# A change to a kernel

A Trainium2 kernel in raw Bass. Each change is traced through the code before it is run; then its result is given, and at the end why.

## The inputs

From the reference program:

~~~python
kernel_name = 'mk_seq_preln_d1_jaxref_r8_1cd66c'
~~~

The reference program's inputs, by name, type and shape:

~~~text
L0_attn_x: float32 [16, 256, 128]
L0_attn_Wq: float32 [8, 128, 128]
L0_attn_bq: float32 [8, 128]
L0_attn_Wk: float32 [8, 128, 128]
L0_attn_bk: float32 [8, 128]
L0_attn_Wv: float32 [8, 128, 128]
L0_attn_bv: float32 [8, 128]
L0_attn_Wo: float32 [8, 128, 128]
L0_attn_bo: float32 [8, 128]
L0_attn_g1: float32 [8, 128]
L0_attn_be1: float32 [8, 128]
L0_attn_g2: float32 [8, 128]
L0_attn_be2: float32 [8, 128]
L0_attn_W1: float32 [8, 128, 512]
L0_attn_c1: float32 [8, 512]
L0_attn_W2: float32 [8, 512, 128]
L0_attn_c2: float32 [8, 128]
L0_attn_gf: float32 [128]
L0_attn_bef: float32 [128]
L0_ffn_gamma: float32 [128]
L0_ffn_beta: float32 [128]
L0_ffn_router_w: float32 [8, 128]
L0_ffn_W1: float32 [8, 128, 512]
L0_ffn_W2: float32 [8, 512, 128]
~~~

## The kernel

This version passes the check below. Parts that the changes do not touch are left out, as marked.

~~~python
from contextlib import ExitStack
import numpy as np
import concourse.bass as bass
from concourse import mybir
F32 = mybir.dt.float32
F32R = mybir.dt.float32r
ALU = mybir.AluOpType
ACT = mybir.ActivationFunctionType
AX = mybir.AxisListType
P = 128
LAYERS = 8
EXPERTS = 8
HEADS, HEAD = 16, 8
FF = 4
HALVES = 8
T = 4
N = T * P
SLOTS = HALVES // 2
QKV = 3 * P
NORMS = 4 + 3 * HALVES
EPS = 1e-5
DEN_EPS = 1e-6
INV_TEMP = 1.0 / 1.5
KVW = P + HEADS
VW = P + 2
C_GIN, C_BIN = 0, 8
C_G1, C_B1 = 16, 24
C_BQ = 32
C_C1 = 40
C_GAMMA, C_BETA = 72, 73
C_END = 74
ROWS = 8
R_GIN, R_BIN, R_BO = 0, 1, 2
R_G1, R_B1, R_C2 = 3, 4, 5
R_BK = 6
def wait(eng, sem, count):
    if not isinstance(count, int) or count > 0:
        eng.wait_ge(sem, count)
def wait_apart(eng, sem, count, passed):
    wait(eng, sem, count)
    if not isinstance(count, int):
        eng.sem_inc(passed, 1)
def upto(l, s, h, per=1, base=0):
    return l * (HALVES * per) + per * (2 * s + h + 1 + base)
def build(nc, x, rows, cols, wqkv, wo, w1, w2, router, out):
    ctx = ExitStack()
    with ctx:
        def sb(name, shape, dt=F32):
            return ctx.enter_context(nc.sbuf_tensor(name, shape, dt))
        def sem(name):
            return ctx.enter_context(nc.semaphore(name))
        bank = [ctx.enter_context(nc.psum_tensor("ps01", [P, 2, 512], F32)),
                ctx.enter_context(nc.psum_tensor("ps23", [P, 2, 512], F32)),
                ctx.enter_context(nc.psum_tensor("ps45", [P, 2, 512], F32)),
                ctx.enter_context(nc.psum_tensor("ps67", [P, 2, 512], F32))]
        def ps(b):
            return bank[b // 2][:, b % 2, :]
# ... lines 58 to 158 left out
        def first_norm(u):
            return hid[u % 2][:, u // 2, :].rearrange("p (t n) -> p t n", t=T)
        LAST = LAYERS - 1
        w1_set = [next_w1, this_w1]
        w2_set = [other_w2, this_w2]
        def final_set(k, u):
            return 4 + k * HALVES + u
        def token_major(x):
            return x[:, :].rearrange("p (t n) -> p t n", t=T)
        def outer_rows(u):
            return (ek[0][:, :, :], ek[1][:, :, :], token_major(eq[0]), token_major(eq[1]))[u % 4]
        def expert_rows(u):
            return (att[0][:, :, :], att[1][:, :, :], token_major(qt[0]), token_major(qt[1]))[u % 4]
        START_BANK = (4, 5, 6, 7, 6, 7, 4, 5)
        block = ctx.enter_context(nc.Block())
        @block.sync
        def _(sp):
            def load_raw(l):
                if not isinstance(l, int) or l > 0:
                    wait_apart(sp, qkv_scaled, l * 8, sp_passed)
                    wait_apart(sp, w1_scaled, l * 8, sp_passed)
                    wait_apart(sp, bias_mm, l * 8, sp_passed)
                sp.dma_start(raw_qkv[:, :], wqkv[bass.ds(l, 1)].rearrange("l p n -> (l p) n")).then_inc(raw_in, 16)
                sp.dma_start(raw_w1[:, :], w1[bass.ds(l, 1)].rearrange("l p n -> (l p) n")).then_inc(raw_in, 16)
            def set_qkv(l):
                wait_apart(sp, qkv_split, l * 8 + 8, sp_passed)
                wait_apart(sp, kvp_mm, upto(l, -1, 1), sp_passed)
                sp.dma_start(this_qkv[:, :, :].bitcast(F32), next_qkv[:, :, :].bitcast(F32)).then_inc(qkv_in, 16)
            def set_wo(l):
                wait_apart(sp, wo_mm, upto(l, -1, 1), sp_passed)
                sp.dma_start(this_wo[:, :], wo[bass.ds(l, 1)].rearrange("l p n -> (l p) n")).then_inc(wo_in, 16)
            def set_w1(l):
                wait_apart(sp, w1_split, l * 8 + 8, sp_passed)
                wait_apart(sp, w1_mm, upto(l, -1, 1, per=FF), sp_passed)
                sp.dma_start(this_w1[:, :, :].bitcast(F32), next_w1[:, :, :].bitcast(F32)).then_inc(w1_in, 16)
            def set_w2(l):
                wait_apart(sp, w2_mm, upto(l, -1, 1), sp_passed)
                sp.dma_start(this_w2[:, :, :],
                             w2[bass.ds(l, 1)].rearrange("l (c p) n -> (l p) c n", p=P)).then_inc(w2_in, 16)
            def load_rows(l):
                wait_apart(sp, rows_summed, l * 8, sp_passed)
                sp.dma_start(row[:, bass.ds(l, 1)].rearrange("p l r n -> p (l r n)"),
                             rows[bass.ds(l, 1)].rearrange("l n -> (l n)").partition_broadcast(P)).then_inc(row_in, 16)
# ... lines 202 to 221 left out
            with sp.Fori(1, LAST) as l:
                layer(l)
            layer(LAST, last=True)
            for e in range(EXPERTS):
                if e == 0:
# ... lines 227 to 243 left out
        def _(pool):
# ... lines 245 to 283 left out
            def split_qkv(l):
                wait_apart(pool, qkv_scaled, l * 8 + 8, pool_passed)
                wait_apart(pool, qkv_in, l * 16, pool_passed)
                g.tensor_scalar(next_qkv[:, 0, :], scaled_qkv[:, :], 1.0, 0.0, ALU.mult, ALU.add).then_inc(qkv_split, 4)
                wait_apart(pool, qkv_split, l * 8 + 4, pool_passed)
                g.tensor_tensor(next_qkv[:, 1, :], scaled_qkv[:, :], next_qkv[:, 0, :].bitcast(F32),
                                ALU.subtract).then_inc(qkv_split, 4)
            def scale_w1(l):
                wait_apart(pool, raw_in, l * 32 + 32, pool_passed)
                wait_apart(pool, w1_split, l * 8, pool_passed)
                g.tensor_copy(gain1[:, :], col[:, bass.ds(l + C_G1, 1)]).then_inc(gain1_done, 8)
                wait_apart(pool, gain1_done, l * 8 + 8, pool_passed)
                g.tensor_scalar(scaled_w1[:, :], raw_w1[:, :], gain1[:, :], 0.0,
                                ALU.mult, ALU.add).then_inc(w1_scaled, 8)
            def hi_w1(l):
                wait_apart(pool, w1_scaled, l * 8 + 8, pool_passed)
                wait_apart(pool, w1_in, l * 16, pool_passed)
                g.tensor_scalar(next_w1[:, 0, :], scaled_w1[:, :], 1.0, 0.0, ALU.mult, ALU.add).then_inc(w1_split, 4)
            def lo_w1(l):
                wait_apart(pool, w1_split, l * 8 + 4, pool_passed)
                g.tensor_tensor(next_w1[:, 1, :], scaled_w1[:, :], next_w1[:, 0, :].bitcast(F32),
                                ALU.subtract).then_inc(w1_split, 4)
# ... lines 306 to 314 left out
            def inv_std1(l, s, h):
                inv_std(h, mv1_done, var1_done, pow1_done, rstd1_done, upto(l, s, h), x1_done, upto(l, s - 1, h))
            def inv_std2(l, s, h):
                inv_std(2 + h, mv2_done, var2_done, pow2_done, rstd2_done, upto(l, s, h, base=8),
                        x2_done, upto(l, s - 1, h, base=8))
            def rows_of(kind, l):
                return row[:, bass.ds(l, 1), kind, :].to_broadcast([P, T, P])
# ... lines 322 to 328 left out
            def resid_f(l, s, h, lw):
                wait_apart(pool, x1_done, upto(l, s, h), pool_passed)
                wait_apart(pool, s2_done, upto(l, s - 1, h), pool_passed)
                g.tensor_tensor(res_f[h][:, :, :], s1[h][:, :, :], rows_of(R_G1, lw), ALU.mult).then_inc(resf_mul, 1)
                wait_apart(pool, resf_mul, upto(l, s, h), pool_passed)
                g.tensor_tensor(res_f[h][:, :, :], res_f[h][:, :, :], rows_of(R_B1, lw), ALU.add).then_inc(resf_done, 1)
            def resid_a(l, s, h, lw):
                scale_resid(l, s, h, lw)
                offset_resid(l, s, h, lw)
            def scale_resid(l, s, h, lw):
                u = (2 * s + h) % HALVES
                wait_apart(pool, x2_done, upto(l, s, h, base=8), pool_passed)
                wait_apart(pool, s1_done, upto(l, s, h), pool_passed)
                g.tensor_tensor(res_a[:, u], s2[h][:, :, :], rows_of(R_GIN, lw), ALU.mult).then_inc(resa_mul, 1)
            def offset_resid(l, s, h, lw):
                u = (2 * s + h) % HALVES
                wait_apart(pool, resa_mul, upto(l, s, h), pool_passed)
                g.tensor_tensor(res_a[:, u], res_a[:, u], rows_of(R_BIN, lw), ALU.add).then_inc(resa_done, 1)
            def prep_router():
# ... lines 348 to 355 left out
                g.tensor_scalar(boff[:, :], ones[:, :], col[:, C_BETA:C_BETA + 1], 0.0, ALU.mult, ALU.add).then_inc(r_prep, 1)
            def prep_expert(e, until_scaled=None):
                dst = w1_set[e % 2]
                if until_scaled is not False:
                    wait(pool, raw_in, 32 * LAYERS + 16 * (e + 1))
                    wait(pool, w1_split, LAYERS * 8)
                    wait(pool, e_split, 2 * e)
                    g.tensor_scalar(scaled_w1[:, :], raw_w1[:, :], col[:, C_GAMMA:C_GAMMA + 1], 0.0,
                                    ALU.mult, ALU.add).then_inc(e_scaled, 1)
                if until_scaled:
                    return
                wait(pool, e_scaled, e + 1)
                if e == 0:
                    wait(pool, w1_in, LAYERS * 16)
                elif e == 1:
                    wait(pool, w1_mm, upto(LAST, SLOTS - 1, 1, per=FF))
                else:
                    wait(pool, up_mm[e % 2], FF * HALVES * (e // 2))
                g.tensor_scalar(dst[:, 0, :], scaled_w1[:, :], 1.0, 0.0, ALU.mult, ALU.add).then_inc(e_split, 1)
                wait(pool, e_split, 2 * e + 1)
                g.tensor_tensor(dst[:, 1, :], scaled_w1[:, :], dst[:, 0, :].bitcast(F32),
                                ALU.subtract).then_inc(e_split, 1)
            def start(u):
                inv_std(2 + u, mv2_done, var2_done, pow2_done, rstd2_done, u + 1)
            def start_resid(u):
                pool.wait_ge(x2_done, u + 1)
                g.tensor_tensor(res_a[:, u], first_norm(u), rows_of(R_BIN, 0), ALU.add).then_inc(resa_done, 1)
            start(0)
            start(1)
            pool.wait_ge(col_in, 16)
            scale_qkv(0)
            split_qkv(0)
            start(2)
            start(3)
            scale_w1(0)
            for u in range(4, HALVES):
                start(u)
            hi_w1(0)
            lo_w1(0)
            sum_rows(0)
            wait(pool, rows_summed, 8)
            for u in range(HALVES):
                start_resid(u)
            def final_inv(k, u):
                i = final_set(k, u)
                pool.wait_ge(f_mv[k], u + 1)
                if k > 0:
                    g.tensor_scalar(shift[i][:, :], mv[i][:, :, 0], -1.0, 0.0, ALU.mult, ALU.add)
                g.tensor_scalar(var[i][:, :], mv[i][:, :, 1], 1.0, EPS, ALU.mult, ALU.add).then_inc(f_var[k], 1)
                pool.wait_ge(f_var[k], u + 1)
                g.tensor_tensor(rstd[i][:, :], var[i][:, :], neg_half[:, :],
                                ALU.pow).then_inc(f_pow[k] if k > 0 else f_rstd[k], 1)
                if k > 0:
                    pool.wait_ge(f_pow[k], u + 1)
                    g.tensor_tensor(shift[i][:, :], shift[i][:, :], rstd[i][:, :], ALU.mult).then_inc(f_rstd[k], 1)
            def offset_input(u):
                g.tensor_tensor(x_all[:, u], x_all[:, u], row[:, LAYERS, R_B1:R_B1 + 1, :].to_broadcast([P, T, P]),
                                ALU.add).then_inc(f_offset, 1)
            def slot(l, s, first, last):
                p1, p2 = not first or s >= 1, not first or s >= 2
                lw1 = l if s >= 1 else l - 1
                lw2 = l if s >= 2 else l - 1
                if p1:
                    inv_std1(l, s - 1, 0)
                    inv_std1(l, s - 1, 1)
                    resid_f(l, s - 1, 0, lw1)
                    resid_f(l, s - 1, 1, lw1)
                if s == 1:
                    if not last:
                        scale_qkv(l + 1)
                    else:
                        prep_router()
                elif s == 2:
                    if not last:
                        scale_w1(l + 1)
                    else:
                        prep_expert(0, until_scaled=True)
                elif s == 3 and not last:
                    lo_w1(l + 1)
                if p2:
                    inv_std2(l, s - 2, 0)
                    scale_resid(l, s - 2, 0, lw2 + 1)
                    inv_std2(l, s - 2, 1)
                    offset_resid(l, s - 2, 0, lw2 + 1)
                    resid_a(l, s - 2, 1, lw2 + 1)
                if s == 0:
                    sum_rows(l + 1)
                elif s == 1:
                    wait_apart(pool, rows_summed, l * 8 + 16, pool_passed)
                    if not last:
                        split_qkv(l + 1)
                elif s == 2:
                    if not last:
                        hi_w1(l + 1)
                    else:
                        prep_expert(0, until_scaled=False)
                if last and s >= 1:
                    offset_input(s - 1)
                if last and s == 3:
                    final_inv(0, 0)
                    final_inv(0, 1)
                    prep_expert(1, until_scaled=True)
            for s in range(SLOTS):
                slot(0, s, True, False)
            with pool.Fori(1, LAST) as l:
                for s in range(SLOTS):
                    slot(l, s, False, False)
            for s in range(SLOTS):
                slot(LAST, s, False, True)
            def start_output(u):
                pool.wait_ge(f_norm[1], u + 1)
                g.tensor_tensor(res_a[:, u], x_all[:, u], outer_rows(u), ALU.add).then_inc(acc_done, 1)
            inv_std1(LAST, 3, 0)
            inv_std1(LAST, 3, 1)
            final_inv(1, 0)
            resid_f(LAST, 3, 0, LAST)
            inv_std2(LAST, 2, 0)
            final_inv(2, 0)
            final_inv(1, 1)
            scale_resid(LAST, 2, 0, LAYERS)
            resid_f(LAST, 3, 1, LAST)
            prep_expert(1, until_scaled=False)
            final_inv(2, 1)
            final_inv(0, 2)
            inv_std2(LAST, 2, 1)
            offset_resid(LAST, 2, 0, LAYERS)
            resid_a(LAST, 2, 1, LAYERS)
            final_inv(1, 2)
            start_output(0)
            start_output(1)
            inv_std2(LAST, 3, 0)
            inv_std2(LAST, 3, 1)
            final_inv(2, 2)
            offset_input(3)
            final_inv(0, 3)
            resid_a(LAST, 3, 0, LAYERS)
            resid_a(LAST, 3, 1, LAYERS)
            start_output(2)
            for u in range(HALVES):
                if 1 <= u and u + 3 < HALVES:
                    offset_input(u + 3)
                    final_inv(0, u + 3)
                if u + 3 < HALVES:
                    final_inv(1, u + 3)
                    final_inv(2, u + 3)
                    start_output(u + 3)
                if u == 3:
                    prep_expert(2, until_scaled=True)
            prep_expert(2, until_scaled=False)
            for e in range(3, EXPERTS):
                prep_expert(e)
        @block.scalar
        def _(act):
            a = nc.scalar
            def load_table(func, column, loaded, count):
                wait(act, loaded, count)
                a.activation(warm[:, column:column + 1], ones[:, 0:1], func).then_inc(loaded, 1)
            def phi_q(l, s, h):
                if s == 0 and h == 0:
                    wait(act, bias_done, l * 8 + 8)
                wait(act, q_mm, upto(l, s, h))
                wait_apart(act, qt_done, upto(l, s - 1, h), act_passed)
                a.activation(eq[h][:, :], ps(3 * h), ACT.Relu, bias=bq_neg[:, bass.ds(l, 1)], scale=-1.0).then_inc(q_rel, 1)
                wait(act, q_rel, upto(l, s, h))
                a.activation(eq[h][:, :], eq[h][:, :], ACT.Exp, scale=-1.0).then_inc(q_exp, 1)
            def phi_k(l, s, h):
                wait(act, kt_done, upto(l, s, h))
                wait(act, k_done, upto(l, s - 1, h))
                a.activation(ek[h][:, :, :], kt[h][:, :, :], ACT.Relu, scale=-1.0).then_inc(k_rel, 1)
                wait(act, k_rel, upto(l, s, h))
                a.activation(ek[h][:, :, :], ek[h][:, :, :], ACT.Exp, scale=-1.0).then_inc(k_exp, 1)
            def split_x1(l, s, h):
                wait(act, t1_mm, upto(l, s, h))
                wait(act, w1_mm, upto(l, s - 1, h, per=FF))
                a.activation(x1_hi[h][:, :], ps(7 if h == 0 else 0), ACT.Copy).then_inc(x1_hi_done, 1)
            def gelu(l, s, h, lw):
                if isinstance(l, int) and l == 0:
                    wait(act, resa_done, HALVES)
                for c in range(FF):
                    if c == 0:
                        wait(act, w2_mm, upto(l, s - 1, h))
                    wait_apart(act, w1_mm, upto(l, s, h, per=FF) - (FF - 1 - c), act_passed)
                    a.activation(hid[h][:, c, :], ps(3 + h + c), ACT.Gelu,
                                 bias=col[:, bass.ds(lw * FF + (C_C1 + c), 1)]).then_inc(hid_done, 1)
            def copy_att(l, s, h):
                wait(act, attt_mm, upto(l, s, h))
                wait(act, wo_mm, upto(l, s - 1, h))
                a.activation(att_t[h][:, :], ps(2 * h), ACT.Copy).then_inc(attt_sb, 1)
            def split_xt(l, s, h, b=None):
                u = (2 * s + h) % HALVES
                wait(act, t2_mm, upto(l, s, h, base=8))
                wait(act, kvp_mm, upto(l, s, h))
                a.activation(xt_hi[:, u], ps(4 + h if b is None else b), ACT.Copy).then_inc(xt_hi_done, 1)
            def scale_rows(i, src, dst, tile_sem):
                for t in range(T):
                    ins = a.activation(dst[:, t, :], src[:, t, :], ACT.Identity, bias=shift[i][:, t:t + 1],
                                       scale=rstd[i][:, t:t + 1])
                ins.then_inc(tile_sem, 1)
            def norm1(l, s, h):
                wait(act, rstd1_done, upto(l, s, h))
                scale_rows(h, s1[h], s1[h], x1_done)
            def norm2(l, s, h):
                wait(act, rstd2_done, upto(l, s, h, base=8))
                scale_rows(2 + h, s2[h], s2[h], x2_done)
            def start(u):
                act.wait_ge(rstd2_done, u + 1)
                scale_rows(2 + u, x_all[:, u], first_norm(u), x2_done)
            def start_split(u):
                split_xt(-1, u // 2, u % 2, b=START_BANK[u])
            start(0)
            start(1)
            start_split(0)
            start_split(1)
            start(2)
            start(3)
            def slot(l, s, first, last):
                p1, p2 = not first or s >= 1, not first or s >= 2
                lw = l if s >= 1 else l - 1
                phi_q(l, s, 0)
                phi_k(l, s, 0)
                if p1:
                    norm1(l, s - 1, 0)
                phi_q(l, s, 1)
                if p1:
                    split_x1(l, s - 1, 0)
                    norm1(l, s - 1, 1)
                phi_k(l, s, 1)
                if first and s == 0:
                    start_split(2)
                    start_split(3)
                    for u in range(4, HALVES):
                        start(u)
                    start_split(4)
                    start_split(5)
                if p1:
                    split_x1(l, s - 1, 1)
                    load_table(ACT.Gelu, 0, gelu_table, l * SLOTS + (s - 1))
                    gelu(l, s - 1, 0, lw)
                if p2:
                    norm2(l, s - 2, 0)
                if p1:
                    gelu(l, s - 1, 1, lw)
                copy_att(l, s, 0)
                copy_att(l, s, 1)
                if p2:
                    if not (last and s >= 2):
                        split_xt(l, s - 2, 0)
                    norm2(l, s - 2, 1)
                    if not (last and s >= 2):
                        split_xt(l, s - 2, 1)
                if first and s == 0:
                    start_split(6)
                    start_split(7)
                load_table(ACT.Exp, 1, exp_table, l * SLOTS + s)
            act.wait_ge(const_done, 1)
            for s in range(SLOTS):
                slot(0, s, True, False)
            with act.Fori(1, LAST) as l:
                for s in range(SLOTS):
                    slot(l, s, False, False)
            for s in range(SLOTS):
                slot(LAST, s, False, True)
            def sum_norm(u):
                act.wait_ge(f_rstd[1], u + 1)
                wait(act, acc_done, u - 3)
                wait(act, f_mv[2], u - 3)
                scale_rows(final_set(1, u), x_all[:, u], outer_rows(u), f_norm[1])
            def expert_norm(u):
                act.wait_ge(f_rstd[2], u + 1)
                act.wait_ge(f_norm[1], u + 1)
                wait(act, ft_mm, u - 3)
                scale_rows(final_set(2, u), outer_rows(u), expert_rows(u), f_norm[2])
            def split_rows(u):
                act.wait_ge(ft_mm, u + 1)
                a.activation(xt_hi[:, u], ps(7), ACT.Copy).then_inc(xn_hi, 1)
            def silu(r, k, u, buf):
                for c in range(FF):
                    wait_apart(act, up_mm[k], r * (FF * HALVES) + (FF * u + c + 1), act_passed)
                    a.activation(hid[buf][:, c, :], ps(c), ACT.Silu,
                                 bias=e_bias[:, bass.ds(r * 2 + k, 1), c]).then_inc(up_done[k], 1)
            norm1(LAST, 3, 0)
            norm1(LAST, 3, 1)
            split_x1(LAST, 3, 0)
            split_x1(LAST, 3, 1)
            sum_norm(0)
            gelu(LAST, 3, 0, LAST)
            norm2(LAST, 2, 0)
            gelu(LAST, 3, 1, LAST)
            expert_norm(0)
            sum_norm(1)
            split_rows(0)
            expert_norm(1)
            norm2(LAST, 2, 1)
            def exponentials(p):
                act.wait_ge(r_sub, p + 1)
                a.activation(ex[:, :, :], ex[:, :, :], ACT.Exp, scale=INV_TEMP).then_inc(r_ex, 1)
            act.wait_ge(eb_done, 1)
            wait(act, w2_mm, upto(LAST, 3, 1))
            silu(0, 0, 0, 0)
            split_rows(1)
            act.wait_ge(eb_done, 2)
            silu(0, 1, 0, 1)
            sum_norm(2)
            norm2(LAST, 3, 0)
            norm2(LAST, 3, 1)
            exponentials(0)
            expert_norm(2)
            act.wait_ge(down_mm[0], 1)
            silu(0, 0, 1, 0)
            split_rows(2)
            sum_norm(3)
            act.wait_ge(down_mm[1], 1)
            silu(0, 1, 1, 1)
            expert_norm(3)
            split_rows(3)
            sum_norm(4)
            for u in range(2, HALVES):
                if u % 2 == 0:
                    exponentials(u // 2)
                if u + 2 < HALVES:
                    expert_norm(u + 2)
                act.wait_ge(down_mm[0], u)
                silu(0, 0, u, 0)
                act.wait_ge(down_mm[1], u)
                silu(0, 1, u, 1)
                if u + 2 < HALVES:
                    split_rows(u + 2)
                if u + 3 < HALVES:
                    sum_norm(u + 3)
            def silu_sweep(r, k):
                wait(act, eb_done, r * 2 + (k + 1))
                before = (lambda n: r * HALVES + (n - HALVES)) if k == 0 else (lambda n: r * HALVES + n)
                for u in range(HALVES):
                    if u == 0 and k == 0:
                        wait(act, down_mm[0], r * HALVES)
                    if u < 2:
                        wait(act, down_mm[1 - k], before(HALVES - 1 + u))
                    else:
                        wait(act, down_mm[k], r * HALVES + (u - 1))
                    silu(r, k, u, u % 2)
            with act.Fori(1, EXPERTS // 2) as r:
                silu_sweep(r, 0)
                silu_sweep(r, 1)
        @block.vector
        def _(dve):
            d = nc.vector
            stats = [0]
            def moments(i, src, stats, mvs, count):
                for t in range(T):
                    ins = d.bn_stats(stat[i][:, t, :], src[:, t, :])
                ins.then_inc(stats, 1)
                wait_apart(dve, stats, count, dve_passed)
                for t in range(T):
                    ins = d.bn_aggr(mv[i][:, t, :], stat[i][:, t, :])
                ins.then_inc(mvs, 1)
            def keys_values(l, s, h):
                wait(dve, kvp_mm, upto(l, s, h))
                wait(dve, kvm_mm, upto(l, s - 1, h))
                for half in two:
                    b = (1, 4)[h] + half
                    src = ps(b).rearrange("p (t n) -> p t n", t=2)
                    bias = row[:, bass.ds(l, 1), R_BK:R_BK + 2, :]
                    ins = d.tensor_tensor(kt[h][:, 2 * half:2 * half + 2, :], src[:, :, 0:P],
                                          bias[:, 0, 0:1, :].to_broadcast([P, 2, P]), ALU.add)
                ins.then_inc(kt_done, 1)
                for half in two:
                    b = (1, 4)[h] + half
                    src = ps(b).rearrange("p (t n) -> p t n", t=2)
                    bias = row[:, bass.ds(l, 1), R_BK:R_BK + 2, :]
                    ins = d.tensor_tensor(v[h][:, 2 * half:2 * half + 2, 0:P], src[:, :, P:2 * P],
                                          bias[:, 0, 1:2, :].to_broadcast([P, 2, P]), ALU.add)
                ins.then_inc(v_done, 1)
            def queries(l, s, h):
                wait(dve, q_exp, upto(l, s, h))
                wait(dve, att_mm, upto(l, s - 1, h))
                d.scalar_tensor_tensor(out=qt[h][:, :], in0=ps(3 * h), scalar=bq_one[:, bass.ds(l, 1)],
                                       in1=eq[h][:, :], op0=ALU.add, op1=ALU.max).then_inc(qt_done, 1)
            def keys(l, s, h):
                wait(dve, k_exp, upto(l, s, h))
                d.scalar_tensor_tensor(out=kt[h][:, :, :], in0=kt[h][:, :, :], scalar=1.0,
                                       in1=ek[h][:, :, :], op0=ALU.add, op1=ALU.max).then_inc(k_done, 1)
            def mask_kv(l, s, h):
                wait(dve, kvm_mm, upto(l, s, h))
                wait(dve, att_mm, upto(l, s - 1, h))
                src = ps(1 + h).rearrange("p (q n) -> p q n", q=2)
                d.tensor_tensor(kv[h][:, :, 0:P], src[:, :, 0:P],
                                mask[:, 0:P].unsqueeze(1).to_broadcast([P, 2, P]), ALU.mult)
                for q in two:
                    ins = d.tensor_scalar(kv[h][:, q, P:KVW], mask[:, P:KVW], src[:, q, P:P + 1], None, ALU.mult)
                ins.then_inc(kv_done, 1)
            def attend(l, s, h):
                wait(dve, att_mm, upto(l, s, h))
                wait(dve, attt_mm, upto(l, s - 1, h))
                src = bank[h][:, :, 0:2 * KVW].rearrange("p b (t n) -> p b t n", t=2)
                d.tensor_scalar(den[h][:, :, :].rearrange("p (b t) c -> p b t c", b=2), src[:, :, :, P:KVW], DEN_EPS, None,
                                ALU.add).then_inc(den_done, 1)
                wait(dve, den_done, upto(l, s, h))
                d.reciprocal(rec[h][:, :, :], den[h][:, :, :]).then_inc(rec_done, 1)
                wait(dve, rec_done, upto(l, s, h))
                for b in two:
                    ins = d.tensor_tensor(
                        att[h][:, 2 * b:2 * b + 2, :].rearrange("p t (a c) -> p t a c", c=HEAD),
                        src[:, b, :, 0:P].rearrange("p t (a c) -> p t a c", c=HEAD),
                        rec[h][:, 2 * b:2 * b + 2, :].unsqueeze(3).to_broadcast([P, 2, HEADS, HEAD]), ALU.mult)
# ... lines 760 to 768 left out
            def moments1(l, s, h):
                wait(dve, s1_done, upto(l, s, h))
                wait(dve, rstd1_done, upto(l, s - 1, h))
                moments(h, s1[h], stat1_done, mv1_done, upto(l, s, h))
            def lo_x1(l, s, h):
                wait(dve, x1_hi_done, upto(l, s, h))
                wait(dve, w1_mm, upto(l, s - 1, h, per=FF))
                d.tensor_tensor(x1_lo[h][:, :], ps(7 if h == 0 else 0), x1_hi[h][:, :].bitcast(F32),
                                ALU.subtract).then_inc(x1_lo_done, 1)
            def add_res2(l, s, h, lastl=False):
                wait(dve, w2_mm, upto(l, s, h))
                wait(dve, resf_done, upto(l, s, h))
                if not (lastl and s >= 1):
                    wait(dve, t2_mm, upto(l, s - 1, h, base=8))
                wait(dve, resa_mul, upto(l, s - 1, h))
                d.tensor_tensor(s2[h][:, :, :], ps(3 if h == 0 else 6).rearrange("p (t n) -> p t n", t=T),
                                res_f[h][:, :, :], ALU.add).then_inc(s2_done, 1)
            def moments2(l, s, h):
                wait(dve, s2_done, upto(l, s, h))
                wait(dve, rstd2_done, upto(l, s - 1, h, base=8))
                moments(2 + h, s2[h], stat2_done, mv2_done, upto(l, s, h, base=8))
            def lo_xt(l, s, h, b=None):
                u = (2 * s + h) % HALVES
                wait(dve, xt_hi_done, upto(l, s, h, base=8))
                d.tensor_tensor(xt_lo[:, u], ps(4 + h if b is None else b), xt_hi[:, u].bitcast(F32), ALU.subtract).then_inc(xt_lo_done, 1)
# ... lines 794 to 806 left out
            def start(u):
                dve.wait_ge(x_in[u], 16)
                moments(2 + u, x_all[:, u], stat2_done, mv2_done, u + 1)
            def start_lo(u):
                lo_xt(-1, u // 2, u % 2, b=START_BANK[u])
# ... lines 812 to 818 left out
            def final_moments(k, u, src):
# ... lines 820 to 827 left out
                ins.then_inc(f_mv[k], 1)
            def stack_moments(u):
                wait(dve, resa_done, upto(LAST, 0, u, base=8))
                final_moments(0, u, res_a[:, u])
            def slot(l, s, first, last):
                p1, p2 = not first or s >= 1, not first or s >= 2
                if s == 0:
                    wait(dve, bias_done, l * 8 + 8)
                if p1:
                    moments1(l, s - 1, 0)
                keys_values(l, s, 0)
                if p1:
                    moments1(l, s - 1, 1)
                queries(l, s, 0)
                keys(l, s, 0)
                keys_values(l, s, 1)
                queries(l, s, 1)
                if p1:
                    lo_x1(l, s - 1, 0)
                if p2:
                    add_res2(l, s - 2, 1, last)
                mask_kv(l, s, 0)
                keys(l, s, 1)
                if p2:
                    moments2(l, s - 2, 0)
                if p1:
                    lo_x1(l, s - 1, 1)
                if first and s == 0:
                    start_lo(2)
                    start_lo(3)
                mask_kv(l, s, 1)
                attend(l, s, 0)
                attend(l, s, 1)
                if first and s == 0:
                    start_lo(4)
                    start_lo(5)
                if p2:
                    moments2(l, s - 2, 1)
                if last and s == 3:
                    stack_moments(0)
                    stack_moments(1)
                if p2 and not (last and s >= 2):
                    lo_xt(l, s - 2, 0)
                if p1:
                    add_res2(l, s - 1, 0, last)
                add_res1(l, s, 0)
                add_res1(l, s, 1)
                if first and s == 0:
                    start_lo(6)
                    start_lo(7)
                if p2 and not (last and s >= 2):
                    lo_xt(l, s - 2, 1)
                if s == 2 and not last:
                    biases(l + 1)
                if s == 2 and last:
                    dve.wait_ge(eb_mm, 1)
                    d.tensor_copy(r_bias[:, :], ps(1)[:, 0:EXPERTS]).then_inc(rb_done, 1)
                    d.tensor_copy(e_bias[:, 0, :], ps(1)[:, 260:260 + FF]).then_inc(eb_done, 1)
            for s in range(SLOTS):
                slot(0, s, True, False)
            with dve.Fori(1, LAST) as l:
                for s in range(SLOTS):
                    slot(l, s, False, False)
            for s in range(SLOTS):
                slot(LAST, s, False, True)
            def outer_residual(u):
                i = final_set(0, u)
                dve.wait_ge(f_rstd[0], u + 1)
                dve.wait_ge(f_offset, u + 1)
                y = kt[u % 2]
                for t in range(T):
                    ins = d.scalar_tensor_tensor(out=y[:, t, :], in0=res_a[:, u, t, :], scalar=mv[i][:, t, 0:1],
                                                 in1=row[:, LAYERS, R_G1, :], op0=ALU.subtract, op1=ALU.mult)
                ins.then_inc(f_gain, 1)
                dve.wait_ge(f_gain, u + 1)
                for t in range(T):
                    ins = d.scalar_tensor_tensor(out=x_all[:, u, t, :], in0=y[:, t, :], scalar=rstd[i][:, t:t + 1],
                                                 in1=x_all[:, u, t, :], op0=ALU.mult, op1=ALU.add)
                ins.then_inc(f_sum, 1)
                dve.wait_ge(f_sum, u + 1)
                final_moments(1, u, x_all[:, u])
            def expert_moments(u):
                dve.wait_ge(f_norm[1], u + 1)
                final_moments(2, u, outer_rows(u))
            def lo_rows(u):
                dve.wait_ge(xn_hi, u + 1)
                d.tensor_tensor(xt_lo[:, u], ps(7), xt_hi[:, u].bitcast(F32), ALU.subtract).then_inc(xn_lo, 1)
            steps = [0]
            def link(ins):
                steps[0] += 1
                ins.then_inc(r_step, 1)
                dve.wait_ge(r_step, steps[0])
            def logits(p):
                dve.wait_ge(r_mm, p + 1)
                link(d.tensor_tensor(ex[:, :, :], ps(6)[:, 0:2 * T * EXPERTS].rearrange("p (t e) -> p t e", t=2 * T),
                                     r_bias[:, :].unsqueeze(1).to_broadcast([P, 2 * T, EXPERTS]), ALU.add))
                link(d.tensor_reduce(mx[:, :], ex[:, :, :], AX.X, ALU.max))
                d.tensor_tensor(ex[:, :, :], ex[:, :, :], mx[:, :].unsqueeze(2).to_broadcast([P, 2 * T, EXPERTS]),
                                ALU.subtract).then_inc(r_sub, 1)
            def over_experts(x):
                return x[:, :].unsqueeze(2).to_broadcast([P, 2 * T, EXPERTS])
            def choose(src, k):
                link(d.tensor_reduce(mx[:, :], src[:, :, :], AX.X, ALU.max))
                link(d.tensor_tensor(key[:, :, :], src[:, :, :], over_experts(mx), ALU.is_equal))
                link(d.tensor_tensor(key[:, :, :], key[:, :, :],
                                     order[:, :].unsqueeze(1).to_broadcast([P, 2 * T, EXPERTS]), ALU.mult))
                link(d.tensor_reduce(mx[:, :], key[:, :, :], AX.X, ALU.max))
                link(d.tensor_tensor(best[k][:, :, :], key[:, :, :], over_experts(mx), ALU.is_equal))
            def routing(p):
                dve.wait_ge(r_ex, p + 1)
                choose(ex, 0)
                link(d.scalar_tensor_tensor(out=rest[:, :, :], in0=best[0][:, :, :], scalar=-2.0, in1=ex[:, :, :],
                                            op0=ALU.mult, op1=ALU.add))
                choose(rest, 1)
                d.tensor_reduce(total[:, :], ex[:, :, :], AX.X, ALU.add)
                link(d.tensor_tensor(best[0][:, :, :], best[0][:, :, :], best[1][:, :, :], ALU.add))
                link(d.reciprocal(total[:, :], total[:, :]))
                link(d.tensor_tensor(best[0][:, :, :], best[0][:, :, :], ex[:, :, :], ALU.mult))
                d.tensor_tensor(gate[:, :, 2 * T * p:2 * T * p + 2 * T].rearrange("p e t -> p t e"), best[0][:, :, :],
                                over_experts(total), ALU.mult).then_inc(gate_done, 1)
            def combine(r, k, u, b):
                wait(dve, down_mm[k], r * HALVES + (u + 1))
                for t in range(T):
                    ins = d.scalar_tensor_tensor(
                        out=res_a[:, u, t, :], in0=ps(b)[:, t * P:(t + 1) * P],
                        scalar=gate[:, bass.ds(r * 2 + k, 1), T * u + t], in1=res_a[:, u, t, :],
                        op0=ALU.mult, op1=ALU.add)
                ins.then_inc(comb[k], 1)
            moments1(LAST, 3, 0)
            moments1(LAST, 3, 1)
            add_res2(LAST, 2, 1, True)
            outer_residual(0)
            lo_x1(LAST, 3, 0)
            lo_x1(LAST, 3, 1)
            moments2(LAST, 2, 0)
            expert_moments(0)
            outer_residual(1)
            add_res2(LAST, 3, 0, True)
            stack_moments(2)
            expert_moments(1)
            moments2(LAST, 2, 1)
            lo_rows(0)
            outer_residual(2)
            dve.wait_ge(eb_mm, 2)
            d.tensor_copy(e_bias[:, 1, :], ps(5)[:, 0:FF]).then_inc(eb_done, 1)
            lo_rows(1)
            moments2(LAST, 3, 0)
            add_res2(LAST, 3, 1, True)
            moments2(LAST, 3, 1)
            expert_moments(2)
            stack_moments(3)
            def weigh(k, u):
                if k == 0:
                    dve.wait_ge(gate_done, u // 2 + 1)
                    dve.wait_ge(acc_done, u + 1)
                else:
                    dve.wait_ge(comb[0], u + 1)
                combine(0, k, u, 4 + k)
            logits(0)
            outer_residual(3)
            routing(0)
            weigh(0, 0)
            stack_moments(4)
            weigh(1, 0)
            lo_rows(2)
            expert_moments(3)
            outer_residual(4)
            stack_moments(5)
            expert_moments(4)
            lo_rows(3)
            weigh(0, 1)
            for u in range(2, HALVES):
                if u % 2 == 0:
                    logits(u // 2)
                if u + 4 < HALVES:
                    stack_moments(u + 4)
                if u % 2 == 0:
                    routing(u // 2)
                weigh(1, u - 1)
                if u + 3 < HALVES:
                    outer_residual(u + 3)
                if u + 2 < HALVES:
                    lo_rows(u + 2)
                if u + 3 < HALVES:
                    expert_moments(u + 3)
                if u == HALVES - 1:
                    dve.wait_ge(eb_mm, 3)
                    d.tensor_copy(e_bias[:, 2, :], ps(7)[:, 0:FF]).then_inc(eb_done, 1)
                weigh(0, u)
            dve.wait_ge(comb[0], HALVES)
            combine(0, 1, HALVES - 1, 5)
            def combine_sweep(r, k, last=False):
                for u in range(HALVES):
                    if u == 0:
                        wait(dve, comb[1 - k], r * HALVES + (HALVES if k == 1 else 0))
                    combine(r, k, u, 4 + u % 2)
                    if u == 3 and not last:
                        wait(dve, eb_mm, r * 2 + (k + 2))
                        d.tensor_copy(e_bias[:, bass.ds(r * 2 + (k + 1), 1), :],
                                      ps(7)[:, 0:FF].unsqueeze(1)).then_inc(eb_done, 1)
            with dve.Fori(1, EXPERTS // 2 - 1) as r:
                combine_sweep(r, 0)
                combine_sweep(r, 1)
            combine_sweep(EXPERTS // 2 - 1, 0)
            combine_sweep(EXPERTS // 2 - 1, 1, last=True)
        @block.tensor
        def _(pe):
            t_ = nc.tensor
            def three(out_, a_hi, a_lo, b_hi, b_lo):
                t_.matmul(out_, a_hi, b_hi, start=True, stop=False)
                t_.matmul(out_, a_hi, b_lo, start=False, stop=False)
                return t_.matmul(out_, a_lo, b_hi, start=False, stop=True)
            def project(l, s, h, first, last):
                u = (2 * s + h) % HALVES
                if s == 0 and h == 0:
                    wait(pe, qkv_in, l * 16 + 16)
                wait(pe, xt_lo_done, upto(l, s, h))
                if h == 1:
                    wait(pe, s2_done, upto(l, s - 2, 0))
                three(ps(3 * h), this_qkv[:, 0, 0:P], this_qkv[:, 1, 0:P], xt_hi[:, u], xt_lo[:, u]).then_inc(q_mm, 1)
                if h == 1 and not (last and s == 3):
                    wait(pe, xt_lo_done, (2 if s == 0 else HALVES) if first and s < 3 else upto(l, s - 3, 1, base=8))
                elif h == 0 and ((s == 3 and not last) or (first and s == 0)):
                    wait(pe, bias_done, l * 8 + (16 if s == 3 else 8))
                elif h == 0 and s == 3:
                    wait(pe, eb_done, 1)
                for t in range(T):
                    b = ps((1, 4)[h] + t // 2)[:, (t % 2) * 256:(t % 2) * 256 + 256]
                    tile = slice(t * P, (t + 1) * P)
                    ins = three(b, xt_hi[:, u, tile], xt_lo[:, u, tile], this_qkv[:, 0, P:QKV], this_qkv[:, 1, P:QKV])
                ins.then_inc(kvp_mm, 1)
            def key_value(l, s, h):
                wait(pe, k_done, upto(l, s, h))
                wait(pe, v_done, upto(l, s, h))
                for q in two:
                    for t in two:
                        ins = t_.matmul(ps(1 + h)[:, q * 256:q * 256 + P + 1], kt[h][:, 2 * q + t, :],
                                        v[h][:, 2 * q + t, 0:P + 1], start=t == 0, stop=t == 1)
                ins.then_inc(kvm_mm, 1)
            def attention(l, s, h, first):
                wait(pe, kv_done, upto(l, s, h))
                wait(pe, qt_done, upto(l, s, h))
                if h == 0:
                    wait(pe, x1_lo_done, upto(l, s - 1, 1))
                else:
                    wait(pe, hid_done, upto(l, s - 1, 0, per=FF) - 3)
                for t in range(T):
                    ins = t_.matmul(bank[h][:, t // 2, (t % 2) * KVW:(t % 2 + 1) * KVW], qt[h][:, t * P:(t + 1) * P],
                                    kv[h][:, t // 2, :], start=True, stop=True)
                ins.then_inc(att_mm, 1)
            def flip(b, src):
                for t in range(T):
                    ins = t_.transpose(ps(b)[:, t * P:(t + 1) * P], src[:, t, :], ident[:, :])
                return ins
            def flip_att(l, s, h):
                wait(pe, att_done, upto(l, s, h))
                flip(2 * h, att[h]).then_inc(attt_mm, 1)
            def out_proj(l, s, h):
                if s == 0 and h == 0:
                    wait(pe, wo_in, l * 16 + 16)
                wait(pe, attt_sb, upto(l, s, h))
                wait(pe, hid_done, upto(l, s - 1, 1, per=FF) - h)
                for t in range(T):
                    ins = t_.matmul(ps(7 - h)[:, t * P:(t + 1) * P], att_t[h][:, t * P:(t + 1) * P], this_wo[:, :],
                                    start=True, stop=True)
                ins.then_inc(wo_mm, 1)
            def flip_x1(l, s, h, tail=False):
                wait(pe, x1_done, upto(l, s, h))
                if h == 1 and not tail:
                    wait(pe, qt_done, upto(l, s + 1, 0))
                flip(7 if h == 0 else 0, s1[h]).then_inc(t1_mm, 1)
# ... lines 1099 to 1126 left out
            def flip_x2(l, s, h):
                wait(pe, x2_done, upto(l, s, h, base=8))
                wait(pe, hid_done, upto(l, s + 1, 1, per=FF) - 3 + h)
                flip(4 + h, s2[h]).then_inc(t2_mm, 1)
            def bias_products(l):
# ... lines 1132 to 1135 left out
                b = ps(1)
                t_.matmul(b[:, 0:2 * P], boff[:, :], raw_qkv[:, P:QKV], start=True, stop=True)
                t_.matmul(b[:, 256:257], raw_qkv[:, 0:P], col[:, bass.ds(l + C_BIN, 1)], start=True, stop=True)
                for c in range(FF):
                    ins = t_.matmul(b[:, 260 + c:261 + c], raw_w1[:, c * P:(c + 1) * P], col[:, bass.ds(l + C_B1, 1)],
                                    start=True, stop=True)
                ins.then_inc(bias_mm, 8)
            def router_bias():
                pe.wait_ge(r_prep, 4)
                t_.matmul(ps(1)[:, 0:EXPERTS], boff[:, :], r_raw[:, :], start=True, stop=True).then_inc(rb_mm, 1)
            def expert_bias(e, b, at):
                wait(pe, raw_in, 32 * LAYERS + (e * 16 + 16))
                for c in range(FF):
                    ins = t_.matmul(ps(b)[:, at + c:at + c + 1], raw_w1[:, c * P:(c + 1) * P],
                                    col[:, C_BETA:C_BETA + 1], start=True, stop=True)
                ins.then_inc(eb_mm, 1)
            pe.wait_ge(const_done, 1)
            def start(u):
                pe.wait_ge(x2_done, u + 1)
                if 4 <= u < 6:
                    pe.wait_ge(xt_lo_done, u - 1)
                elif u >= 6:
                    pe.wait_ge(v_done, 2)
                flip(START_BANK[u], first_norm(u)).then_inc(t2_mm, 1)
# ... lines 1160 to 1162 left out
            def slot(l, s, first, last):
                p1, p2 = not first or s >= 1, not first or s >= 2
                lw1 = l if s >= 1 else l - 1
                lw2 = l if s >= 2 else l - 1
                project(l, s, 0, first, last)
                project(l, s, 1, first, last)
                if first and s == 0:
                    start(2)
                    start(3)
                if p2:
                    ff_down(l, s - 2, 1, lw2, between=lambda: flip_x1(l, s - 1, 0))
                elif p1:
                    flip_x1(l, s - 1, 0)
                key_value(l, s, 0)
                if p1:
                    ff_up(l, s - 1, 0, lw1, between=lambda: flip_x1(l, s - 1, 1))
                key_value(l, s, 1)
                attention(l, s, 0, first)
                attention(l, s, 1, first)
                if p1:
                    ff_up(l, s - 1, 1, lw1)
                if first and s == 0:
                    start(4)
                    start(5)
                flip_att(l, s, 0)
                if p2 and not (last and s >= 2):
                    flip_x2(l, s - 2, 0)
                flip_att(l, s, 1)
                if p1:
                    ff_down(l, s - 1, 0, lw1)
                if first and s == 0:
                    pe.wait_ge(xt_lo_done, 6)
                out_proj(l, s, 0)
                out_proj(l, s, 1)
                if first and s == 0:
                    start(6)
                    start(7)
                if p2 and not (last and s >= 2):
                    flip_x2(l, s - 2, 1)
                if s == 2 and not last:
                    bias_products(l + 1)
                if s == 2 and last:
                    router_bias()
                    expert_bias(0, 1, 260)
            for s in range(SLOTS):
                slot(0, s, True, False)
            with pe.Fori(1, LAST) as l:
                for s in range(SLOTS):
                    slot(l, s, False, False)
            for s in range(SLOTS):
                slot(LAST, s, False, True)
            ff_down(LAST, 2, 1, LAST)
            flip_x1(LAST, 3, 0, tail=True)
            flip_x1(LAST, 3, 1, tail=True)
            ff_up(LAST, 3, 0, LAST)
            ff_up(LAST, 3, 1, LAST)
            ff_down(LAST, 3, 0, LAST)
            ff_down(LAST, 3, 1, LAST)
            def flip_rows(u):
                pe.wait_ge(f_norm[2], u + 1)
                wait(pe, xn_lo, u)
                flip(7, expert_rows(u)).then_inc(ft_mm, 1)
# ... lines 1225 to 1306 left out
            sweep(EXPERTS // 2 - 1, 0)
            sweep(EXPERTS // 2 - 1, 1, last=True)
            wait(pe, comb[1], (EXPERTS // 2 - 1) * HALVES + HALVES - 2)
            down(EXPERTS // 2 - 1, 1, HALVES - 1, 1, 5)
def kernel(**inputs):
# ... lines 1312 to 1315 left out
    A = "L0_attn_"
    def halves(y):
        return np.ascontiguousarray(y.reshape(HALVES, T, P, P).transpose(0, 2, 1, 3))
# ... lines 1319 to 1337 left out
    args = [nc.dram_tensor(k, v.shape, mybir.dt.from_np(v.dtype), kind="ExternalInput").ap() for k, v in arrays.items()]
    out = nc.dram_tensor("out", (HALVES, P, T, P), F32, kind="ExternalOutput").ap()
# ... lines 1340 to 1344 left out
~~~

## The check

Each version is built for the chip and then run in the instruction-level simulator with its race detector on. The run must end, and the outputs must be finite and agree with the reference within bounds. A version can fail by a data race, a semaphore race, a deadlock, NaN or inf, wrong values, a read of memory that it has not written, or a refusal by the build. The simulator fills memory that was never written with NaN and refuses most reads of bytes that still belong to an earlier tile.

## Change 1, to the kernel above

~~~diff
--- before.py
+++ after.py
@@ -454,7 +454,6 @@
                 if last and s == 3:
                     final_inv(0, 0)
                     final_inv(0, 1)
-                    prep_expert(1, until_scaled=True)
             for s in range(SLOTS):
                 slot(0, s, True, False)
             with pool.Fori(1, LAST) as l:
@@ -469,6 +468,7 @@
             inv_std1(LAST, 3, 1)
             final_inv(1, 0)
             resid_f(LAST, 3, 0, LAST)
+            prep_expert(1, until_scaled=True)
             inv_std2(LAST, 2, 0)
             final_inv(2, 0)
             final_inv(1, 1)
@@ -477,24 +477,31 @@
             prep_expert(1, until_scaled=False)
             final_inv(2, 1)
             final_inv(0, 2)
+            final_inv(0, 3)
             inv_std2(LAST, 2, 1)
+            offset_input(3)
             offset_resid(LAST, 2, 0, LAYERS)
+            final_inv(1, 2)
             resid_a(LAST, 2, 1, LAYERS)
-            final_inv(1, 2)
+            final_inv(1, 3)
+            final_inv(2, 2)
+            inv_std2(LAST, 3, 0)
+            inv_std2(LAST, 3, 1)
+            offset_input(4)
+            final_inv(0, 4)
+            final_inv(2, 3)
             start_output(0)
             start_output(1)
-            inv_std2(LAST, 3, 0)
-            inv_std2(LAST, 3, 1)
-            final_inv(2, 2)
-            offset_input(3)
-            final_inv(0, 3)
+            offset_input(5)
+            final_inv(0, 5)
             resid_a(LAST, 3, 0, LAYERS)
             resid_a(LAST, 3, 1, LAYERS)
             start_output(2)
-            for u in range(HALVES):
-                if 1 <= u and u + 3 < HALVES:
-                    offset_input(u + 3)
-                    final_inv(0, u + 3)
+            start_output(3)
+            for u in range(1, HALVES):
+                if u >= 2 and u + 4 < HALVES:
+                    offset_input(u + 4)
+                    final_inv(0, u + 4)
                 if u + 3 < HALVES:
                     final_inv(1, u + 3)
                     final_inv(2, u + 3)
@@ -645,28 +652,28 @@
             sum_norm(1)
             split_rows(0)
             expert_norm(1)
-            norm2(LAST, 2, 1)
             def exponentials(p):
                 act.wait_ge(r_sub, p + 1)
                 a.activation(ex[:, :, :], ex[:, :, :], ACT.Exp, scale=INV_TEMP).then_inc(r_ex, 1)
             act.wait_ge(eb_done, 1)
             wait(act, w2_mm, upto(LAST, 3, 1))
             silu(0, 0, 0, 0)
+            norm2(LAST, 2, 1)
             split_rows(1)
             act.wait_ge(eb_done, 2)
             silu(0, 1, 0, 1)
             sum_norm(2)
+            sum_norm(3)
+            expert_norm(2)
             norm2(LAST, 3, 0)
             norm2(LAST, 3, 1)
             exponentials(0)
-            expert_norm(2)
+            expert_norm(3)
             act.wait_ge(down_mm[0], 1)
             silu(0, 0, 1, 0)
             split_rows(2)
-            sum_norm(3)
             act.wait_ge(down_mm[1], 1)
             silu(0, 1, 1, 1)
-            expert_norm(3)
             split_rows(3)
             sum_norm(4)
             for u in range(2, HALVES):
@@ -965,17 +972,19 @@
             add_res2(LAST, 3, 0, True)
             stack_moments(2)
             expert_moments(1)
+            stack_moments(3)
             moments2(LAST, 2, 1)
             lo_rows(0)
             outer_residual(2)
             dve.wait_ge(eb_mm, 2)
             d.tensor_copy(e_bias[:, 1, :], ps(5)[:, 0:FF]).then_inc(eb_done, 1)
+            outer_residual(3)
             lo_rows(1)
+            add_res2(LAST, 3, 1, True)
             moments2(LAST, 3, 0)
-            add_res2(LAST, 3, 1, True)
+            expert_moments(2)
             moments2(LAST, 3, 1)
-            expert_moments(2)
-            stack_moments(3)
+            stack_moments(4)
             def weigh(k, u):
                 if k == 0:
                     dve.wait_ge(gate_done, u // 2 + 1)
@@ -984,17 +993,15 @@
                     dve.wait_ge(comb[0], u + 1)
                 combine(0, k, u, 4 + k)
             logits(0)
-            outer_residual(3)
+            expert_moments(3)
             routing(0)
             weigh(0, 0)
-            stack_moments(4)
+            stack_moments(5)
+            outer_residual(4)
             weigh(1, 0)
             lo_rows(2)
-            expert_moments(3)
-            outer_residual(4)
-            stack_moments(5)
+            lo_rows(3)
             expert_moments(4)
-            lo_rows(3)
             weigh(0, 1)
             for u in range(2, HALVES):
                 if u % 2 == 0:
~~~

### Trace

1. Diff in order.
 - Pool slot: `prep_expert(1, until_scaled=True)` leaves LAST, s=3, and lands after `resid_f(LAST, 3, 0)`. It touches scaled_w1, raw_in, e_split and e_scaled.
 - Pool tail: final_inv(0,3), (1,3), (2,2), (2,3), (0,4), (0,5), offset_input(3..5) and start_output(3) move earlier. inv_std2(3,0/1) moves ahead of the start_outputs. The loop starts at u=1, with set 0 on `u + 4`. Touched: x_all, mv, var, rstd, shift, res_a, f_*, acc_done.
 - Scalar: norm2(2,1) goes behind silu(0,0,0,0); sum_norm(3) and expert_norm(2) go ahead of norm2(3,*); expert_norm(3) follows exponentials(0).
 - Vector: stack_moments(3), (4), (5), outer_residual(3), (4), expert_moments(2), (3), (4), add_res2(3,1) and lo_rows(3) are reordered. ps(6), ps(7), kt, s2 and xt_lo are involved.

2. Is each unit still issued once and in order, as the counting waits need?
 - Pool offset_input: 0, 1, 2 in slots, then 3, 4, 5, then u=2 gives 6 and u=3 gives 7.
 - final_inv(0,·): 0, 1 in the slot, then 2, 3, 4, 5, and 6, 7 in the loop. final_inv(1,·): 0, 1, 2, 3, then 4 at u=1 up to 7 at u=4. final_inv(2,·) is the same. start_output: 0..3, then 4..7. The dropped u=0 trip held only set 3 of k=1,2 and start_output(3), all now explicit.
 - Vector stack_moments: 0..5, then u+4 from 6. outer_residual: 0..4, then 5. expert_moments: 0..4, then 5. lo_rows: 0..3, then 4.
 - Scalar sum_norm: 0..4, then 5. expert_norm: 0..3, then 4. norm2 keeps (2,0), (2,1), (3,0), (3,1).
 No count slips.

3. Can moving prep_expert(1) stall something? It waits for raw_in 256+32=288, w1_split 64 and e_split 2, the last from prep_expert(0) in slot s=2. The items now ahead of it are inv_std1(3,*), final_inv(1,0) (outer_residual(0), whose inputs f_rstd[0]=1 and f_offset=1 are issued in the slots) and resid_f(3,0), which needs x1_done(3,0). The printed waits of these need nothing from expert 1. `until_scaled=False` still follows, with e_scaled 2. The SP expert loads are left out.

4. Pool final_inv(0,3) now stands before inv_std2(2,1). It waits f_mv[0] ≥ 4, from stack_moments(3). Does Vector reach that without inv_std2(2,1)? Ahead of it are expert_moments(1) (f_norm[1] ≥ 2, sum_norm(1), f_rstd[1] ≥ 2, final_inv(1,1), earlier on Pool) and add_res2(3,0), whose `resa_mul` count for (2,0) comes from scale_resid(2,0), also earlier. Reached.
 stack_moments(3) waits resa_done 56+12=68: eight at the start plus 60 slot units, through (LAST,1,1). Those came from slot s=3.

5. Vector outer_residual(3) needs f_rstd[0] ≥ 4 and f_offset ≥ 4. The Pool offset_input(3) follows inv_std2(2,1), which needs moments2(2,1); Vector issues that before lo_rows(0). Before outer_residual(3) Vector also waits on eb_mm 2 and xn_hi 1 (split_rows(0), ahead of every silu). No cycle appears.

6. Scalar norm2(2,1) now sits behind `wait(act, w2_mm, upto(LAST, 3, 1))` and silu(0,0,0,0). Who needs x2_done(2,1)? resid_a(2,1), behind it on Pool inv_std2(3,1), then add_res2(3,1) through `resa_mul`. Could silu(0,0,0,0) need s2_done(3,1)? In the passing order lo_rows(1), fed by split_rows(1) behind that same silu, already preceded add_res2(3,1) on Vector. A dependency of the silu on s2_done(3,1) would have closed a cycle there, and that version runs. Pool's final_inv(1,2), ahead of resid_a(2,1), needs outer_residual(2), which is before all of this. lo_rows(1) needs split_rows(1), directly after norm2(2,1). The bodies of up, down and ff_down are left out, so their own waits are unseen.

7. Middle trip, set by set.
 - After add_res2(3,1) and moments2(3,0), expert_moments(2) wants f_norm[1]=3: sum_norm(2), with f_rstd[1]=3 from final_inv(1,2), ahead of resid_a(2,1).
 - That sum_norm stands behind silu(0,1,0,1). Its PE work may follow routing of pair 0, which reads lo_rows(1) and may want bank 6; both lo_rows(1) and add_res2(3,1) precede expert_moments(2).
 - expert_norm(2) needs final_inv(2,2), fed by expert_moments(2). norm2(3,0) needs inv_std2(3,0), after that on Pool, fed by moments2(3,0). inv_std2(3,1) uses moments2(3,1), before logits(0).
 - final_inv(0,4) wants f_mv[0]=5: stack_moments(4), before logits(0), with resa_done 69 from offset_resid(2,0).
 - expert_moments(3) wants f_norm[1]=4: sum_norm(3), f_rstd[1]=4 from final_inv(1,3), fed by outer_residual(3). Satisfied.
 - exponentials(0) wants r_sub=1 from logits(0), and precedes expert_norm(3), so routing(0) is not held by it. expert_norm(3) wants final_inv(2,3), f_mv[2]=4, from expert_moments(3) before routing(0).

8. weigh(0,0) wants acc_done=1. start_output(0) comes after final_inv(2,3), which step 7 clears. Pool final_inv(0,5) wants stack_moments(5), behind weigh(0,0); start_output(0) is ahead of it on Pool. outer_residual(4) wants f_offset=5 and f_rstd[0]=5, both earlier on Pool. lo_rows(3) wants split_rows(3), behind silu(0,1,1,1); both weigh(0,0) and weigh(1,0), which free banks 4 and 5, precede it. lo_rows(2) directly precedes it and gives the xn_lo=3 that flip_rows(3) waits for. expert_moments(4) wants sum_norm(4), f_rstd[1]=5 from final_inv(1,4) at u=1, fed by outer_residual(4).

9. Later trips. u=2: Pool final_inv(0,6) wants stack_moments(6), behind logits(1) and weigh(0,1). weigh(0,1) needs acc_done=2, already given, and logits(1) needs rows 2 and 3, both split. Vector outer_residual(5) wants counts 6, both issued. u=3: final_inv(0,7) wants stack_moments(7), resa_done 72 from resid_a(3,1). u=4: outer_residual(7) wants count 8, given at Pool u=3. The last trip holds nothing changed.

10. Overwrites. Does sum_norm(3) clobber a live buffer? `outer_rows(3)` is eq[1]; rows 0..2 use ek[0], ek[1], eq[0]. queries(LAST,3,1) read eq[1] long before f_rstd[1]=4. expert_norm(3) writes qt[1], last read by attention(LAST,3,1), which the w1_mm and w2_mm chain has passed. sum_norm(4) reuses ek[0] with acc_done ≥ 1 and f_mv[2] ≥ 1.
 outer_residual(3) writes kt[1]; outer_residual(1) read it and waited f_sum=2. offset_input(4), (5) touch x_all slices whose last reader was start, ordered by start_resid's x2_done wait. start_output(3) overwrites res_a[3] after f_norm[1]=4, itself after f_sum=4.

11. s2[1]: add_res2(3,1) now precedes moments2(3,0), but resa_mul (2,1) covers norm2(2,1) and the Pool read, while moments2(2,1) is earlier with its own waits. mv[3] is guarded by rstd2_done. Norm sets 4+8k+u stay distinct, up to 27. On banks: ps(6) and ps(7) keep their Vector order, add_res2(3,1) before logits(0). The Trainium skill's PSUM page makes any two-engine overlap in one bank and quadrant an error; the moved Scalar norms read SBUF only. The stat indexing in final_moments is left out.

12. Weighing: every moved wait has its producer ahead on each queue, and no unit is lost. The riskiest access is add_res2(3,1) rewriting s2[1] with norm2(2,1) now later; `wait(dve, resa_mul, upto(l, s - 1, h))` closes it. The remaining doubt lies in the unprinted PE waits. The forecast is a pass.

Verdict before the run: it passes the check (chance of passing: 87 in 100).

### Result

The version passed the check.

## Why change 1 passed

A near version failed with a data race:

~~~text
RaceCondition: Single-core race (core 0)
READ(var11) without proper synchronization with prior op WRITE(var11) which is Pool instruction #1032, but this READ is only synchronized with Pool instructions through #1027.
Prior Instruction I-1473 :  PL TensorScalarPtr wait:S[f_mv0]>=8 out=[dt.float32@var11_set:[[4, 128], [1, 4]]] in=[dt.float32@mv11_set+1:[[8, 128], [2, 4]], 1, 0.00001] op0=AluOpType.mult reverse0=False op1=AluOpType.add reverse1=False apply_transpose=False is_tensor_scalar_addr=False is_scalar_tensor_tensor=False is_tensor_tensor_scan=False negate_second_output=False  update:S[f_var0]++1
[cut]
~~~

From that version to this one:

~~~diff
--- before.py
+++ after.py
@@ -500,10 +500,7 @@
             start_output(3)
             for u in range(1, HALVES):
-                if u >= 3 and u + 3 < HALVES:
-                    offset_input(u + 3)
-                    final_inv(0, u + 3)
-                if u == 3:
-                    offset_input(7)
-                    final_inv(0, 7)
+                if u >= 2 and u + 4 < HALVES:
+                    offset_input(u + 4)
+                    final_inv(0, u + 4)
                 if u + 3 < HALVES:
                     final_inv(1, u + 3)
~~~

The easiest break was the handover from the explicit `final_inv(0, 3)` to `final_inv(0, 5)` calls to the loop. `u >= 2 and u + 4 < HALVES` is true only for u=2 and u=3, so `offset_input` and `final_inv(0, ...)` are issued for 6 and 7 once each.

The near version ran `u >= 3 and u + 3 < HALVES`, giving 6 at u=3 and 7 at u=4, plus an explicit pair for 7 at u=3. Set 7 was therefore issued twice. The message names it: `wait:S[f_mv0]>=8` writes `var11`, and `final_set(0, 7)` is 4+7=11. The printed prior write is likely the second copy's. The first copy had already brought `f_var[0]` to 8, so `pool.wait_ge(f_var[0], u + 1)` was met without the new write, and the pow read of `var11` was unordered. The skill's GPSIMD page also says consecutive Pool instructions are no barrier between cores.

The deciding rule comes from the code: a counting wait at u+1 covers a write only if each unit is issued once, in order. The second `offset_input(7)` would also add the row to `x_all[:, 7]` twice; that effect on values was not run.

On a chip. No chip run of this version is shown, and a pass in the simulator leaves that open.

The trace in hindsight. The forecast was right. Step 2 decided it: it lists `final_inv(0,·)` as 0, 1, then 2 to 5, then 6 and 7, which is the once-only property the near version broke. The recounts hold: 288, 64, resa_done 68, 69 and 72, and norm sets up to 27. Steps 6 and 7 leaned on left-out PE bodies, with "may want bank 6" a guess; step 11 left final_moments open. The pass settles those doubts for the simulator only. The trace did not say what a duplicated unit would do to the `f_var[0]` wait.

To carry over. When a software-pipelined loop is re-offset and some units are written out by hand, list every unit index issued per counter: a unit issued twice makes its u+1 wait pass on the earlier increment, leaving the new write unordered.
